# A change to a kernel

A Trainium2 kernel in raw Bass for eight cores. Each change is traced through the code before it is run; then its result is given, and at the end why.

## The inputs

From the reference program:

~~~python
kernel_name = 'mk_vit_tower_postln_d1_tok_img256_r4_b70ae5'
~~~

The reference program's inputs, by name, type and shape, before any split over the cores:

~~~text
x: float32 [128, 64, 64, 3]
L0_tok_fc0_w: float32 [3, 32]
L0_tok_fc0_b: float32 [32]
L0_tok_sw0: float32 [32, 32, 20, 20]
L0_tok_cw0: float32 [32, 32]
L0_tok_cb0: float32 [32]
L0_tok_sw1: float32 [32, 32, 20, 20]
L0_tok_cw1: float32 [32, 32]
L0_tok_cb1: float32 [32]
L0_tok_sw2: float32 [32, 32, 20, 20]
L0_tok_cw2: float32 [32, 32]
L0_tok_cb2: float32 [32]
L0_tok_sw3: float32 [32, 32, 20, 20]
L0_tok_cw3: float32 [32, 32]
L0_tok_cb3: float32 [32]
L0_tok_fc1_w: float32 [32, 64]
L0_tok_fc1_b: float32 [64]
L0_tok_fc2_w: float32 [64, 1]
L0_tok_fc2_b: float32 [1]
L0_attn_Wk: float32 [64, 64]
L0_attn_Wv: float32 [64, 64]
L0_attn_Wr: float32 [64, 64]
L0_attn_Wo: float32 [64, 64]
L0_attn_Wk_ffn: float32 [64, 256]
L0_attn_Wv_ffn: float32 [256, 64]
L0_attn_Wr_ffn: float32 [64, 64]
L0_attn_g1: float32 [64]
L0_attn_b1: float32 [64]
L0_attn_g2: float32 [64]
L0_attn_b2: float32 [64]
L0_attn_spatial_decay: float32 [64]
L0_attn_spatial_first: float32 [64]
L0_ffn_W1: float32 [64, 256]
L0_ffn_b1: float32 [256]
L0_ffn_Wg: float32 [256, 8]
L0_ffn_bg: float32 [8]
L0_ffn_Wd: float32 [8, 256, 64]
L0_ffn_bd: float32 [8, 64]
~~~

## The kernel

This version passes the check below. Parts that the changes do not touch are left out, as marked.

~~~python
from contextlib import ExitStack
import numpy as np
import concourse.bass as bass
from concourse import mybir
F32 = mybir.dt.float32
ALU = mybir.AluOpType
ACT = mybir.ActivationFunctionType
AX = mybir.AxisListType
B, HW, CH, MODES, LAYERS = 128, 64, 32, 20, 4
G = 16
CORES = B // G
PAIRS, QUADS = G // 2, G // 4
J = 4
OCTS = PAIRS // J
OCT = 2 * HW * HW
KR = 2 * MODES
HID, E = 256, 8
T64, CT = HW, HW
TOK, TILES = G * HW // 2, G * HW // 128
TAIL_W = (("ident", 128), ("wk", 128), ("wv", 128), ("wr", 128), ("wo", 128), ("wr_f", 128), ("wk_f", 2 * HID), ("w1", 2 * HID),
          ("wv_f", 2 * CT), ("wg", 2 * E), ("wd", 2 * E * CT), ("b1m", 2), ("bd", TOK), ("bg", TILES * E), ("rank", TILES * E),
          ("g1", 1), ("b1", 1), ("g2", 1), ("b2", 1), ("decay", 1), ("first", 1), ("eps", 1))
TAIL_WORDS = sum(words for name, words in TAIL_W)
NEG = -1e38
FC2_COLS = 15 + 32
FC = 128 + FC2_COLS
W_MODES = list(range(0, MODES, 2)) + list(range(1, MODES, 2))
def dft_tables():
    k, n = np.arange(MODES), np.arange(HW)
    ang = 2 * np.pi * np.outer(n, k) / HW
    cos, sin = np.cos(ang) / 8, np.sin(ang) / 8
    over_w = np.zeros((J, HW // 2, 2, 2, MODES // 2, 2, 2))
    over_h = np.zeros((2, HW, 4 * KR))
    h6 = over_h.reshape(2, HW, 2, 2, MODES, 2)
    back_h = np.zeros((128, 2, HW))
    rows = back_h[:2 * KR].reshape(2, 4, 2, 5, 2, HW)
    back_w = np.zeros((128, 2, HW))
    twice = np.where(k == 0, 1.0, 2.0)[:, None]
    for i in range(2):
        h6[i, :, 0, 0, :, i], h6[i, :, 0, 1, :, i] = cos, -sin
        h6[i, :, 1, 0, :, i], h6[i, :, 1, 1, :, i] = sin, cos
        rows[0, :, i, :, i], rows[1, :, i, :, i] = cos.T.reshape(4, 5, HW), -sin.T.reshape(4, 5, HW)
        back_w[64 * i:64 * i + MODES, i], back_w[64 * i + 32:64 * i + 32 + MODES, i] = (twice * cos.T)[W_MODES], (-twice * sin.T)[W_MODES]
    for i in range(J):
        for odd in range(2):
            over_w[i, :, odd, 0, :, i // 2, i % 2], over_w[i, :, odd, 1, :, i // 2, i % 2] = cos[:32, odd::2], -sin[:32, odd::2]
    real = back_h.reshape(128, 128)
    imag = np.zeros((128, 128))
    imag[:KR], imag[KR:2 * KR] = -real[KR:2 * KR], real[:KR]
    return {"t_over_w": over_w.reshape(128, J * KR), "t_over_h": over_h.reshape(128, 4 * KR),
            "t_back_h": np.concatenate([real, imag], axis=1),
            "t_back_w": back_w.reshape(128, 128),
            "t_quads": np.repeat(np.eye(4), CH, axis=0)}
def build(nc, t, out):
    with ExitStack() as ctx:
        def sem(name):
            return ctx.enter_context(nc.semaphore(name))
        MODE_WORDS = CH // 2 * KR * G + 2 * 5 * MODES * CH
        fc0_w = ctx.enter_context(nc.sbuf_tensor("fc0_parts", [128, 256], F32))[:, :]
        WORDS = 53208 - 256 - MODE_WORDS
        arena = ctx.enter_context(nc.sbuf_tensor("arena", [128, WORDS], F32))
        with nc.sbuf_tensor("modes", [128, MODE_WORDS], F32) as modes:
            pass
        parts = ctx.enter_context(nc.sbuf_tensor("parts", [128, MODE_WORDS], F32))
        ps = ctx.enter_context(nc.psum_tensor("ps", [128, 8, 512], F32))
        top = [0]
        def take(n):
            top[0] += n
            assert top[0] <= WORDS, top
            return arena[:, top[0] - n:top[0]]
        over_w, over_h, back_h, back_w = take(J * KR), take(4 * KR), take(256), take(128)
        cwb = take(129)
        cw, cb = cwb[:, 0:128], cwb[:, 128:129]
        biases = take(3)
        fc0_b, fc1_b, fc2_b = (biases[:, i:i + 1] for i in range(3))
        x = take(OCTS * OCT)
        TW = 4096
        T = [take(TW), take(TW)]
        F2 = T[0]
        gel = [T[0][:, 1024 * i:1024 * i + 1024] for i in range(4)]
        Xt = take(3 * 1280 + 256)
        Z = arena[:, top[0] - 8192:top[0]]
        xin = [Z[:, 4096 * o:4096 * o + 4096] for o in range(OCTS)]
        VR = 128
        VROWS = 2 * MODES * CH + 32
        Y = modes[:, 0:CH // 2 * KR * G]
        V = [Y[:, VROWS * qd:VROWS * qd + VROWS] for qd in range(QUADS)]
        SW = 5 * 8 * CH
        stage = take(SW)
        stage_last = Y[:, 6656:6656 + SW]
        SF = 5 * MODES * CH
        S = modes[:, MODE_WORDS - 2 * SF:MODE_WORDS - SF]
        W = [take(8 * 128) for a in range(5)] + [Y[:, a * 1024:(a + 1) * 1024] for a in range(5)]
        W_ALL = arena[:, top[0] - 5 * 1024:top[0]]
        fc0_raw, fc_raw = modes[:, MODE_WORDS - 256:MODE_WORDS], S[:, 0:FC]
        ht = S[:, 512:1024]
        fc2_w = fc_raw[:, 128:FC]
        fc1_w = fc_raw[:, 0:128]
        x0_parts = [parts[:, i:i + 512] for i in (8192, 8704, 9216, 9728, 7168, 7680)]
        halves = [modes[:, MODE_WORDS - 2 * SF + 1024 * i:MODE_WORDS - 2 * SF + 1024 * i + 1024] for i in range(6)]
        quads = take(4)
        idle = W[0][:, 0:512]
        zero = take(1)
        X0_PARTS = (0, 1, 2, 3, 4, 5, 6, 7, 14, 15)
        X_PIECES = [(0, 1024 * i, 1024 * i + 1024) for i in range(4)] + [(1, 0, 2048), (1, 2048, 3072), (1, 3072, 4096)]
        NCONST = 4
        consts, biases_loaded, quads_loaded, layer_w = (sem(n) for n in ("consts", "biases_loaded", "quads_loaded", "layer_w"))
        gated = sem("gated")
        xin_loaded = [sem(f"xin_loaded{i}") for i in range(len(X_PIECES))]
        fc0_loaded, fc0_cut, fc0_split, fc0_ps, x_dve = (sem(n) for n in ("fc0_loaded", "fc0_cut", "fc0_split", "fc0_ps", "x_dve"))
        xin_zeroed, idle_ready, xch_sb, xch_dve, xcl_sb, xcl_pool = (
            sem(n) for n in ("xin_zeroed", "idle_ready", "xch_sb", "xch_dve", "xcl_sb", "xcl_pool"))
        x_ready = sem("x_ready")
        halves_sb, halves_dve, t_sb, y_ps, y_sb = (sem(n) for n in ("halves_sb", "halves_dve", "t_sb", "y_ps", "y_sb"))
        f2_ps, f2_sb, xt_sb = sem("f2_ps"), sem("f2_sb"), sem("xt_sb")
        staged, w_spread, a_spread = [sem(f"staged{i}") for i in range(3)], sem("w_spread"), sem("a_spread")
        mix_ps, s_sb = sem("mix_ps"), sem("s_sb")
        v_loaded = [sem(f"v_loaded{i}") for i in range(QUADS)]
        z_ps, z_dve, z_act, o_ps = sem("z_ps"), sem("z_dve"), sem("z_act"), sem("o_ps")
        fc_loaded = sem("fc_loaded")
        fc1_ps, g_sb, fc2_ps, ht_sb = (sem(n) for n in ("fc1_ps", "g_sb", "fc2_ps", "ht_sb"))
        tp_ps = sem("tp_ps")
        tail_loaded, stored, dve_step, var_in, std_in = (sem(n) for n in ("tail_loaded", "stored", "dve_step", "var_in", "std_in"))
        ln_in, hT_sb, kvr_ps, y_in, wo_ps = sem("ln_in"), sem("hT_sb"), sem("kvr_ps"), sem("y_in"), sem("wo_ps")
        kf_ps, r2_ps, relu_sb, kk_sb, vf_ps = sem("kf_ps"), sem("r2_ps"), sem("relu_sb"), sem("kk_sb"), sem("vf_ps")
        w1_ps, hid_sb, hid_lo_sb, wd_split, lg_ps = (sem(n) for n in ("w1_ps", "hid_sb", "hid_lo_sb", "wd_split", "lg_ps"))
        prod_sb, ex_ps, gates_in, gT_ps, gT_sb = sem("prod_sb"), sem("ex_ps"), sem("gates_in"), sem("gT_ps"), sem("gT_sb")
        bd_ps, bd_sb, v_in, sig_sb, scan_in = sem("bd_ps"), sem("bd_sb"), sem("v_in"), sem("sig_sb"), sem("scan_in")
        top_in, past_in, p_in, exp_sb, logits_in = sem("top_in"), sem("past_in"), sem("p_in"), sem("exp_sb"), sem("logits_in")
        centred, summed, prod_act = sem("centred"), sem("summed"), sem("prod_act")
        pool_y, x1_in, hx_in, out_ready = sem("pool_y"), sem("x1_in"), sem("hx_in"), sem("out_ready")
        block = ctx.enter_context(nc.Block())
        def bank(i):
            return ps[:, i, :]
        Y_RING, F2_RING, S_RING, Z_RING = (2, 3, 6, 7), (4, 5, 1, 7), (0, 2, 3, 6), (2, 3, 1, 0)
        OUT_PAIRS = (4, 6)
        HID_RING, EX_RING, TP_BANKS = (0, 1, 2, 4), (3, 5, 6), ((0, 7), (6, 0), (6, 0))
        WARM_FIRST = 4
        WARM = (3, 1, 11, 3, 1, 4, 1, 1)
        FC1_PAIRS, FC2_BANK = (0, 4, 6), 2
        def fc_block(n):
            return G * (n % 2) + n // 2
        def fc_x(n):
            return x[own(n), 512 * fc_block(n // 2):512 * fc_block(n // 2) + 512]
        def own(n):
            return slice(64 * (n % 2), 64 * (n % 2) + 64)
        def r(ap):
            return ap.bitcast(mybir.dt.float32r)
        def bank8(i):
            return ps[:, i, :].rearrange("p (h w) -> p h w", h=8)
        def x_piece(c):
            o, c0 = divmod(512 * c, 4096)
            return [i for i, (a, b0, b1) in enumerate(X_PIECES) if a == o and b0 <= c0 < b1][0]
        def load_x(eng, pieces):
            for i in pieces:
                o, c0, c1 = X_PIECES[i]
                if o == 0 or c0 >= 512 * (X0_PARTS[8] - 8):
                    src = t["x"][o, :, c0:c1].rearrange("(o p) f -> o p f", o=1)
                    eng.dma_start(xin[o][:, c0:c1], src.to_broadcast([4, 32, c1 - c0])).then_inc(xin_loaded[i], 16)
                else:
                    eng.wait_ge(xin_zeroed, i - 3)
                    eng.dma_start(xin[1][0:32, c0:c1], t["x"][1, :, c0:c1]).then_inc(xin_loaded[i], 16)
        def xcols(c, i):
            o, k = divmod(c, 8)
            return x[:, o * OCT:(o + 1) * OCT].rearrange("p (h i w) -> p i h w", h=HW, i=2)[:, i, 8 * k:8 * k + 8, :]
        ACT_SPREADS = {7: 4, 12: 6}
        POOL_SPREADS = {n: i + 1 for i, n in enumerate(n for n in range(15) if n not in ACT_SPREADS)}
# ... lines 168 to 170 left out
        def x0_part(c):
            return x0_parts[c % 4 if c < 8 else 4 + X0_PARTS.index(c) - 8]
        def fc0_bank(p, i):
            return ((2 * p + 2) % 8 if p < FC0_FIRST else (0, 4)[p % 2]) + i
        def x0_done(p):
            return 3 * (p + 1) // 2 if p % 2 else 3 * p // 2 + 2
        def fc0_products(c):
            return 2 * FC0_ORDER.index(c) + 2
        def x_rows(l, u, hh):
            if l:
                return (l - 1) * 32 + 24 + 16 * (u // 2) + 8 * (hh + 1)
            b = 8 * (u // 2) + 4 * hh
            return x0_done(max(FC0_ORDER.index(c) for c in range(b, b + 4)))
        def half_sums(eng, ops, l, q, done):
            e, u, hh, odd = l * 16 + q, q // 4, q // 2 % 2, q % 2
            if e >= 6:
                eng.wait_ge(t_sb, e - 5)
            eng.wait_ge(x_ready, x_rows(l, u, hh))
            src = x[:, u // 2 * OCT:(u // 2 + 1) * OCT].rearrange(
                "p (h i v w) -> p i v h w", h=HW, i=2, v=2)[:, u % 2, :, 32 * hh:32 * hh + 32, :]
            ops.tensor_tensor(halves[e % 6].rearrange("p (h w) -> p h w", w=32), src[:, 0], src[:, 1],
                              ALU.subtract if odd else ALU.add).then_inc(done, 1)
        def spread(n, by_act=False):
            tt, a = divmod(n, 5)
            Q = 4 if tt < 2 else 2
            dst = W[n % 10].rearrange("p (m q f) -> p m q f", m=8, q=4)[:, :, 0:Q]
            src = (stage, stage, stage_last)[tt][:, a * 256:(a + 1) * 256].rearrange("p (m o f) -> p m o f", m=8, o=1)
            if by_act:
                for q in range(Q):
                    nc.scalar.activation(dst[:, :, q], src[:, :, 0], ACT.Identity,
                                         scale=quads[:, q:q + 1]).then_inc(a_spread, 1)
                return
            own = quads[:, 0:Q].rearrange("p (o q u) -> p o q u", o=1, u=1)
            nc.gpsimd.tensor_tensor(dst, src.to_broadcast([128, 8, Q, CH]), own.to_broadcast([128, 8, Q, CH]),
                                    ALU.mult).then_inc(w_spread, 1)
        def s_part(s, tt, a):
            return s[:, a * 640:a * 640 + 640].rearrange("p (o y) -> p o y", o=CH)[:, :, 8 * tt:min(8 * tt + 8, MODES)]
        def z_step(n):
            qd, k = divmod(n, 8)
            dst = Z[0:VR, :].rearrange("p (h r o) -> p h r o", h=HW, r=J)[:, :, qd % 2::2]
            return dst[:, :, :, 4 * k:4 * k + 4], bank(Z_RING[n % 4])[0:VR, :].rearrange("p (o r h) -> p h r o", o=4, r=2)
        def load_v(eng, qd, i):
            for kr in range(2):
                p0 = 8 * kr + 4 * (qd // 2) + 2 * i + qd % 2
                src = S[p0:p0 + 113:16, :].rearrange("p (a f) -> p a f", a=5)
                c0 = i * MODES * CH
                eng.dma_start(V[qd][KR * kr:KR * kr + KR, c0:c0 + MODES * CH], src).then_inc(v_loaded[qd], 16)
        tail_w = W_ALL[:, 0:TAIL_WORDS]
        c0, cut = 0, {}
        for name, words in TAIL_W:
            cut[name] = tail_w[:, c0:c0 + words]
            c0 += words
        bufs = [x[:, TOK * i:TOK * i + TOK] for i in range(2 * G)]
        (dev, hT, decay_t, v_sb, r_sb, top_now, carry_e, new_e, past_e, now_e,
# ... lines 225 to 228 left out
        PROD, POOL_SUMS = (E + 1) * CT, TILES - 2
        ACT_PRODUCTS = (3, 6)
# ... lines 231 to 236 left out
        gT = Z[:, PROD * TILES + 640:PROD * TILES + 768]
        def starts(ap):
            return ap.rearrange("p (q t) -> p q t", t=T64)[:, :, 0:1]
        def by_row(ap):
            return ap.rearrange("p (m h) -> p h m", h=4)
        def by_tile(ap):
            return ap.rearrange("p (h m) -> p h m", h=4)
        def part(ap, h):
            return ap[:, 128 * h:128 * h + 128]
        def products(n):
            acts = len([m for m in ACT_PRODUCTS if m <= n])
            return (prod_act, acts) if n in ACT_PRODUCTS else (prod_sb, n + 1 - acts)
        def gated_tile(n):
            return 2 * (n % 4) + n // 4
        def tail_tensor(pe):
            mm = nc.tensor.matmul
            def keep_warm(n):
                for _ in range(n):
                    mm(bank(3), cut["ident"], cut["wd"][:, 0:TOK], start=True, stop=True)
            def turn(i, src):
                for h in range(4):
                    pe.wait_ge(ln_in, 2 * i + h // 2 + 1)
                    ins = nc.tensor.transpose(part(bank(TP_BANKS[i][h // 2]), h % 2), part(src, h), cut["ident"])
                    if h % 2:
                        ins.then_inc(tp_ps, 1)
            def hidden(w, filled):
                for i in range(2):
                    for m in range(2):
                        c = HID * i + 128 * m
                        mm(bank(HID_RING[2 * i + m]), cut[w][:, c:c + 128], hT, start=True, stop=True).then_inc(filled, 1)
            pe.wait_ge(tail_loaded, 16)
            keep_warm(WARM[0])
# ... lines 269 to 271 left out
            for b, w in ((1, "wk"), (2, "wv"), (4, "wr")):
                mm(bank(b), cut[w], hT, start=True, stop=True).then_inc(kvr_ps, 1)
            keep_warm(WARM[2])
            pe.wait_ge(y_in, 1)
            for h in range(4):
                mm(part(bank(5), h), by_row(past_p)[:, h], cut["wo"], start=True, stop=True).then_inc(wo_ps, 1)
            keep_warm(WARM[3])
            turn(1, dev)
# ... lines 280 to 282 left out
            for h in range(4):
                mm(part(bank(7), h), part(hT, h), cut["wr_f"], start=True, stop=True).then_inc(r2_ps, 1)
            for i in range(2):
                pe.wait_ge(kk_sb, 2 * i + 2)
# ... lines 287 to 308 left out
            for n in range(TILES):
# ... lines 310 to 321 left out
                if n == 1:
# ... lines 323 to 325 left out
                    pe.wait_ge(gT_sb, 1)
                    mm(bank(1), gT[0:64, :], cut["bd"][0:64, :], start=False, stop=True).then_inc(bd_ps, 1)
        def tail_scalar(act):
            tables = [0]
            def table(f):
                nc.scalar.activation(spare[:, tables[0]:tables[0] + 1], cut["eps"], f)
                tables[0] += 1
            def norm(i):
                act.wait_ge(var_in, i + 1)
                nc.scalar.activation(rstd, mv.rearrange("p (k s) -> p k s", s=2)[:, :, 1], ACT.Sqrt,
                                     bias=cut["eps"]).then_inc(std_in, 1)
            def turned(i, dst, gain=1.0, bias=0.0):
                for k in range(2):
                    act.wait_ge(tp_ps, 2 * i + k + 1)
                    src = bank(TP_BANKS[i][k])[:, 0:256].rearrange("p (h m) -> p h m", h=2)
                    nc.scalar.activation(dst[:, 2 * k:2 * k + 2], src, ACT.Identity, scale=gain, bias=bias).then_inc(hT_sb, 1)
            act.wait_ge(tail_loaded, 16)
            table(ACT.Sqrt)
# ... lines 344 to 348 left out
            for i, ap in enumerate((carry_e, new_e, now_e)):
                act.wait_ge(scan_in, i + 1)
                nc.scalar.activation(ap, ap, ACT.Exp).then_inc(exp_sb, 1)
            act.wait_ge(past_in, 1)
            nc.scalar.activation(past_e, past_e, ACT.Exp).then_inc(exp_sb, 1)
# ... lines 354 to 368 left out
            for f in range(4):
                act.wait_ge(w1_ps, f + 1)
                nc.scalar.activation(hid[:, TOK * f:TOK * f + TOK], bank(HID_RING[f]), ACT.Gelu,
                                     bias=cut["b1m"][:, f % 2:f % 2 + 1]).then_inc(hid_sb, 1)
            table(ACT.Exp)
            act.wait_ge(logits_in, 1)
# ... lines 375 to 417 left out
        def tail_vector(dve):
            steps, norms = [0], [0]
            def step(ins):
                steps[0] += 1
                ins.then_inc(dve_step, 1)
                dve.wait_ge(dve_step, steps[0])
            tt, stt = nc.vector.tensor_tensor, nc.vector.scalar_tensor_tensor
            reduce = nc.vector.tensor_reduce
            def tile(ap, k):
                return ap[:, CT * k:CT * k + CT]
            def moments(src, k):
                return nc.vector.bn_stats(bn[:, 6 * k:6 * k + 6], tile(src, k))
            def aggregate(k):
                return nc.vector.bn_aggr(mv[:, 2 * k:2 * k + 2], bn[:, 6 * k:6 * k + 6])
            def tiles(ap):
                return ap.rearrange("p (k c) -> p k c", c=CT)
            def normalise(src, dst, done):
                norms[0] += 1
                dve.wait_ge(var_in, norms[0])
                means = mv.rearrange("p (k s) -> p k s", s=2)[:, :, 0:1]
                tt(tiles(dst), tiles(src), means.to_broadcast([128, TILES, CT]), ALU.subtract).then_inc(centred, 1)
                dve.wait_ge(std_in, norms[0])
                step(nc.vector.reciprocal(rstd, rstd))
                dve.wait_ge(centred, norms[0])
                for i in range(2):
                    half, k = dst[:, TOK // 2 * i:TOK // 2 * (i + 1)], slice(TILES // 2 * i, TILES // 2 * (i + 1))
                    scale = rstd[:, k].rearrange("p (k o) -> p k o", o=1).to_broadcast([128, TILES // 2, CT])
                    tt(tiles(half), tiles(half), scale, ALU.mult).then_inc(done, 1)
            def layer_norm(src, dst, done):
                for k in range(TILES):
                    ins = moments(src, k)
                step(ins)
                for k in range(TILES):
                    ins = aggregate(k)
                ins.then_inc(var_in, 1)
                normalise(src, dst, done)
# ... lines 454 to 501 left out
            for f in range(4):
# ... lines 503 to 505 left out
                tt(r(hid_lo[:, c]), hid[:, c], hid_hi[:, c], ALU.subtract).then_inc(hid_lo_sb, 1)
            def te(ap):
                return ap.rearrange("p (k e) -> p k e", e=E)
            def over_e(ap):
                return ap.rearrange("p (k o) -> p k o", o=1).to_broadcast([128, TILES, E])
            dve.wait_ge(lg_ps, 1)
# ... lines 512 to 523 left out
            def product(n):
                k = gated_tile(n)
                dve.wait_ge(ex_ps, n + 1)
                tt(prod[k][:, CT:PROD].rearrange("p (e c) -> p e c", e=E), bank(EX_RING[n % 3]).rearrange("p (e c) -> p e c", e=E),
                   gate[:, E * k:E * k + E].rearrange("p (e o) -> p e o", o=1).to_broadcast([128, E, CT]),
                   ALU.mult).then_inc(prod_sb, 1)
            def expert_sum(n):
                k = gated_tile(n)
                dve.wait_ge(bd_sb, 1)
                if n < POOL_SUMS:
                    dve.wait_ge(summed, n + 1)
                else:
                    dve.wait_ge(*products(n))
                m = 1 + (E // 2 if n < POOL_SUMS else E)
                step(reduce(tile(moe, k), prod[k][:, 0:CT * m].rearrange("p (e c) -> p c e", e=m), AX.X, ALU.add))
                step(moments(moe, k))
                return aggregate(k)
# ... lines 541 to 552 left out
        def _(pool):
# ... lines 554 to 569 left out
            def fold(l, quarters):
                for q in quarters:
                    half_sums(pool, nc.gpsimd, l, q, halves_sb)
# ... lines 573 to 577 left out
            for l in range(LAYERS):
# ... lines 579 to 586 left out
                if l + 1 < LAYERS:
                    pool.wait_ge(staged[0], l * 16 + 32)
                    for n in range(5):
                        spread(n)
                    for qd in range(QUADS):
                        pool.wait_ge(v_loaded[qd], 64 * (l + 1))
                    fold(l + 1, range(16))
            tail_gpsimd(pool)
        @block.sync
        def _(sp):
            load_x(sp, range(1))
            sp.dma_start(fc0_raw, t["fc0_w"]).then_inc(fc0_loaded, 16)
            load_x(sp, range(1, 7))
            for dst, name in ((over_w, "t_over_w"), (over_h, "t_over_h"),
                              (back_h, "t_back_h"), (back_w, "t_back_w")):
                sp.dma_start(dst, t[name]).then_inc(consts, 16)
            sp.dma_start(stage, t["sw"][0, 0:128]).then_inc(staged[0], 16)
            sp.wait_ge(w_spread, 5)
            sp.dma_start(stage, t["sw"][0, 128:256]).then_inc(staged[1], 16)
            for l in range(LAYERS):
                sp.wait_ge(x_ready, l * 32 + 24)
                sp.dma_start(cwb, t["cwb"][l]).then_inc(layer_w, 16)
                sp.wait_ge(f2_ps, l * 12 + 12)
                sp.dma_start(stage_last[0:64, :], t["sw"][l, 256:320]).then_inc(staged[2], 16)
                sp.wait_ge(s_sb, l * 15 + 15)
                load_v(sp, 0, 0)
                for qd in range(1, QUADS):
                    for i in range(2):
                        load_v(sp, qd, i)
                sp.wait_ge(w_spread, l * 13 + 13)
                if l + 1 < LAYERS:
# ... lines 618 to 622 left out
            sp.dma_start(tail_w, t["tail_w"]).then_inc(tail_loaded, 16)
            for qd in range(QUADS):
                sp.wait_ge(v_loaded[qd], 64 * LAYERS)
            sp.dma_start(fc_raw, t["fc_w"]).then_inc(fc_loaded, 16)
            for i in range(2):
                c = slice(TOK // 2 * i, TOK // 2 * (i + 1))
                sp.wait_ge(out_ready, i + 1)
                sp.dma_start(out[:, c], res[:, c]).then_inc(stored, 16)
            sp.wait_ge(stored, 32)
        @block.tensor
        def _(pe):
            mm = nc.tensor.matmul
            pe.wait_ge(idle_ready, 1)
            for n in range(WARM_FIRST):
                mm(bank(1), idle[:, 0:128], idle, start=True, stop=True)
            pe.wait_ge(fc0_split, 2)
            def fc0(p):
                c = FC0_ORDER[p]
                if p >= 4:
                    pe.wait_ge(x_ready, x0_done(p - (4 if p < FC0_FIRST else 2)))
                if c < 8:
                    pe.wait_ge(xcl_sb, c + 1)
# ... lines 645 to 648 left out
                for i in range(2):
                    w = slice(128 * i, 128 * i + 128)
                    lhsT, rhs = ((r(fc0_w[:, w]), r(x0_part(c))) if c in X0_PARTS else
                                 (fc0_raw[:, w], xin[1][:, 512 * (c - 8):512 * (c - 8) + 512]))
                    mm(bank(fc0_bank(p, i)), lhsT, rhs, start=True, stop=True).then_inc(fc0_ps, 1)
            for p in range(FC0_FIRST):
                fc0(p)
            for l in range(LAYERS):
                pe.wait_ge(consts, 16 * NCONST)
                for u in range(4):
                    pe.wait_ge(t_sb, l * 16 + 4 * (u + 1))
                    for k in range(8):
                        n = 8 * u + k
                        if n in (0, 2):
                            pe.wait_ge(x_ready, (l * 32 + (24 if n else 21)) if l else x0_done(10 if n else 12))
                        if n >= 4:
                            pe.wait_ge(y_sb, l * 32 + n - 3)
                        for c in range(2):
                            o = bank(Y_RING[n % 4])[:, 160 * c:160 * c + 160].rearrange("p (x v m) -> p x v m", x=2, v=2)
                            for odd in range(2):
                                for p in range(0, 128, 64):
                                    c0 = odd * 2048 + (2 * k + c) * 128
                                    m = mm(o[p:p + 64, :, odd], T[u % 2][:, c0 + p // 64:c0 + 128:2], over_w[:, 80 * odd:80 * odd + 80],
                                           start=True, stop=True)
                        m.then_inc(y_ps, 1)
                        if l == 0 and n < 8 * OCTS - FC0_FIRST:
                            fc0(FC0_FIRST + n)
                for n in range(12):
                    tt, k = divmod(n, 4)
                    M = 128 if tt < 2 else 64
                    if tt == 0:
# ... lines 680 to 682 left out
                    for c in range(4):
                        for ri in range(2):
                            for p in range(0, M, 64):
                                c0 = ((4 * k + c) * 2 + ri) * MODES * G + tt * 128 + p
                                m = mm(bank(F2_RING[n % 4])[p:p + 64, 2 * KR * c:2 * KR * c + 2 * KR], Y[:, c0:c0 + 64],
                                       over_h[:, 2 * KR * ri:2 * KR * ri + 2 * KR], start=ri == 0, stop=ri == 1)
                    m.then_inc(f2_ps, 1)
                for n in range(15):
                    tt, a = divmod(n, 5)
                    P = 128 if tt < 2 else 64
                    pe.wait_ge(xt_sb, l * 3 + tt + 1)
                    if n in ACT_SPREADS:
                        pe.wait_ge(a_spread, l * 6 + ACT_SPREADS[n])
                    else:
                        pe.wait_ge(w_spread, l * 13 + POOL_SPREADS[n])
                    if n >= 4:
                        pe.wait_ge(s_sb, l * 15 + n - 3)
                    for b in range(4):
                        for k2 in range(2):
                            c0 = tt * 1280 + (5 * b + a) * 64
                            lhsT = Xt[0:P, c0 + 32 * k2:c0 + 32 * k2 + 32]
                            o = bank(S_RING[n % 4])[32 * b:32 * b + 32, 0:2 * P].rearrange("p (q k o) -> p q k o", k=2, o=CH)
                            c1 = (2 * b + k2) * 128
                            m = mm(o[:, :, k2], lhsT, W[n % 10][0:P, c1:c1 + P], start=True, stop=True)
                    m.then_inc(mix_ps, 1)
                def back_over_h(qd, steps=range(8)):
                    pe.wait_ge(v_loaded[qd], 64 * (l + 1))
                    for k in steps:
                        n = 8 * qd + k
                        if n >= 4:
                            pe.wait_ge(z_act if n % 2 else z_dve, l * 16 + n // 2 - 1)
                        for c in range(4):
                            for part in range(4):
                                i, rr = divmod(part, 2)
                                c0 = i * MODES * CH + (4 * k + c) * MODES
                                m = mm(bank(Z_RING[n % 4])[32 * part:32 * part + 32, 128 * c:128 * c + 128],
                                       V[qd][:, c0:c0 + 32], back_h[:, 128 * rr:128 * rr + 128], start=True, stop=True)
                        m.then_inc(z_ps, 1)
                def channels(n):
                    for i in range(2):
                        mm(bank8(OUT_PAIRS[n % 2] + i), cw, xcols(n, i), start=True, stop=False)
                def finish(o):
                    pe.wait_ge(z_dve, l * 16 + 8 * (o + 1))
                    pe.wait_ge(z_act, l * 16 + 8 * (o + 1))
                    for k in range(8):
                        n = 8 * o + k
                        if k >= 2:
                            pe.wait_ge(x_ready, l * 32 + 24 + 2 * n - 2)
                            channels(n)
                        for h in range(8):
                            z0 = (8 * k + h) * 128
                            for i in range(2):
                                q = slice(64 * i, 64 * i + 64)
                                m = mm(bank(OUT_PAIRS[n % 2] + i)[:, 64 * h:64 * h + 64], Z[q, z0:z0 + 128],
                                       back_w[q, q], start=False, stop=h == 7)
                        m.then_inc(o_ps, 2)
                pe.wait_ge(layer_w, l * 16 + 16)
                channels(0)
                pe.wait_ge(s_sb, l * 15 + 15)
                channels(1)
                back_over_h(0)
                back_over_h(1)
                back_over_h(2, range(4))
                finish(0)
                pe.wait_ge(x_ready, l * 32 + 24 + 14)
                channels(8)
                back_over_h(2, range(4, 8))
                back_over_h(3)
                pe.wait_ge(x_ready, l * 32 + 24 + 16)
                channels(9)
                finish(1)
            def fc2(n):
                v, half = divmod(n, 2)
                q, b = 2 * half + v % 2, v // 2
                pe.wait_ge(g_sb, v + 1)
                ins = mm(bank(FC2_BANK)[32 * q:32 * q + 32, :], fc2_w[:, 15 - b:47 - b], gel[v % 4][:, 512 * half:512 * half + 512],
                         start=b == 0, stop=b == G - 1)
                if half:
                    ins.then_inc(fc2_ps, 1)
            pe.wait_ge(fc_loaded, 16)
            for v in range(2 * G):
                if v < 3:
                    pe.wait_ge(x_ready, (148, 150, 152)[v])
                else:
                    pe.wait_ge(g_sb, v - 2)
                for half in range(2):
                    ins = mm(bank(FC1_PAIRS[v % 3] + half), fc1_w[own(half)], fc_x(2 * v + half), start=True, stop=True)
                ins.then_inc(fc1_ps, 1)
                if v % 2 and v >= 3:
                    for m in range(2 * v - 6, 2 * v - 2):
                        fc2(m)
            for n in range(4 * G - 4, 4 * G):
                fc2(n)
            tail_tensor(pe)
        @block.scalar
        def _(act):
            act.wait_ge(biases_loaded, 16)
            def x0(p):
                for i in range(2):
                    if i and p in DVE_X0.values():
                        continue
                    if p - 1 in DVE_X0.values():
                        act.wait_ge(x_dve, list(DVE_X0.values()).index(p - 1) + 1)
                    act.wait_ge(fc0_ps, 2 * p + i + 1)
                    ins = nc.scalar.activation(xcols(FC0_ORDER[p], i), bank8(fc0_bank(p, i)), ACT.Identity, bias=fc0_b)
                    if i == 0 or p % 2:
                        ins.then_inc(x_ready, 1)
            for p in range(FC0_FIRST):
                x0(p)
            for l in range(LAYERS):
                act.wait_ge(consts, 16 * NCONST)
                if l:
                    act.wait_ge(w_spread, l * 13)
                for n in range(32):
                    u, k = divmod(n, 8)
                    act.wait_ge(y_ps, l * 32 + n + 1)
                    dst = Y[:, k * 1280:(k + 1) * 1280].rearrange("p (k i w) -> p k i w", i=2, w=8)
                    src = bank(Y_RING[n % 4])[:, 0:320].rearrange("p (k i w) -> p k i w", i=2, w=2)
                    nc.scalar.activation(dst[:, :, :, 2 * u:2 * u + 2], src, ACT.Identity).then_inc(y_sb, 1)
                    if l == 0 and n < 8 * OCTS - FC0_FIRST:
                        x0(FC0_FIRST + n)
                act.wait_ge(quads_loaded, 16)
                act.wait_ge(staged[1], l * 16 + 16)
                act.wait_ge(f2_ps, l * 12 + 10)
                spread(7, by_act=True)
                act.wait_ge(staged[2], l * 16 + 16)
                act.wait_ge(mix_ps, l * 15 + 3)
                spread(12, by_act=True)
                act.wait_ge(s_sb, l * 15 + 15)
                load_v(act, 0, 1)
                act.wait_ge(layer_w, l * 16 + 16)
                for n in range(16):
                    if n % 8 == 0:
                        for m in range(2 * n + 1, 2 * n + 16, 2):
                            act.wait_ge(z_ps, l * 32 + m + 1)
                            dst, src = z_step(m)
                            nc.scalar.activation(dst, src, ACT.Identity).then_inc(z_act, 1)
                    act.wait_ge(o_ps, l * 32 + 2 * n + 2)
                    b = OUT_PAIRS[n % 2]
                    dst = x[:, 1024 * n:1024 * n + 1024].rearrange("p (h i w) -> p h i w", i=2, w=HW)
                    src = ps[:, b:b + 2, :].rearrange("p i (h w) -> p h i w", w=HW)
                    nc.scalar.activation(dst, src, ACT.Gelu, bias=cb).then_inc(x_ready, 2)
            for v in range(2 * G):
                act.wait_ge(fc1_ps, v + 1)
                if v >= 4:
                    act.wait_ge(fc2_ps, v - 3)
                pair = ps[:, FC1_PAIRS[v % 3]:FC1_PAIRS[v % 3] + 2, :].rearrange("p b f -> p (b f)")
                nc.scalar.activation(gel[v % 4], pair, ACT.Gelu, bias=fc1_b).then_inc(g_sb, 1)
            tail_scalar(act)
        @block.vector
        def _(dve):
            nc.vector.memset(idle, 0.0).then_inc(idle_ready, 1)
            for o, c0, c1 in X_PIECES[4:6]:
                nc.vector.memset(xin[o][:, c0:c1], 0.0).then_inc(xin_zeroed, 1)
            dve.wait_ge(fc0_loaded, 16)
            nc.vector.tensor_copy(r(fc0_w), fc0_raw).then_inc(fc0_cut, 1)
            dve.wait_ge(fc0_cut, 1)
            for q in (1, 3):
                p = slice(32 * q, 32 * q + 32)
                nc.vector.tensor_tensor(r(fc0_w[p]), fc0_raw[p], fc0_w[p], ALU.subtract).then_inc(fc0_split, 1)
            def turn(l, u, quarter):
                e = l * 16 + 4 * u + quarter
                hh, odd = divmod(quarter, 2)
                if l == 0 and odd:
                    dve.wait_ge(halves_dve, e // 2 + 1)
                else:
                    dve.wait_ge(halves_sb, e - 7 if l else e // 2 + 1)
                src = halves[e % 6].rearrange("p (h w) -> p h w", w=32)
                dst = T[u % 2][:, 2048 * odd:2048 * odd + 2048].rearrange(
                    "p (c h e) -> p h c e", h=HW, e=2)[:, 32 * hh:32 * hh + 32]
                nc.vector.transpose(dst, src).then_inc(t_sb, 1)
            def fold_and_turn(u, hh):
                half_sums(dve, nc.vector, 0, 4 * u + 2 * hh + 1, halves_dve)
                turn(0, u, 2 * hh)
                turn(0, u, 2 * hh + 1)
            def x0(p):
                dve.wait_ge(biases_loaded, 16)
                dve.wait_ge(fc0_ps, 2 * p + 2)
                nc.vector.tensor_scalar(xcols(FC0_ORDER[p], 1), bank8(fc0_bank(p, 1)), fc0_b, None, ALU.add).then_inc(x_dve, 1)
            for c in range(8):
                if c in DVE_HIGH:
# ... lines 864 to 877 left out
            for l in range(LAYERS):
                for u in range(1, 4):
                    if u == 1 and l:
                        dve.wait_ge(x_ready, l * 32 + 24)
                    if u >= 2:
                        dve.wait_ge(y_ps, l * 32 + 8 * (u - 1))
# ... lines 884 to 889 left out
                for n in range(12):
                    tt, k = divmod(n, 4)
                    M = 128 if tt < 2 else 64
                    if n == 8:
                        dve.wait_ge(xt_sb, l * 3 + 1)
                    dve.wait_ge(f2_ps, l * 12 + n + 1)
                    c0 = tt % 2 * 1280
                    dst = F2[0:M, c0:c0 + 1280].rearrange("p (k g c) -> p k g c", g=CH // 2, c=2)
                    src = bank(F2_RING[n % 4])[0:M, 0:8 * KR].rearrange("p (g k c) -> p k g c", g=4, c=2)
                    nc.vector.tensor_copy(dst[:, :, 4 * k:4 * k + 4], src).then_inc(f2_sb, 1)
                    if k == 3:
                        dve.wait_ge(f2_sb, l * 12 + n + 1)
                        dst = Xt[0:M, tt * 1280:(tt + 1) * 1280].rearrange("p (x k r i) -> p r x k i",
                                                                           x=MODES, k=4, r=2)
                        for ri in range(2):
                            m = nc.vector.transpose(dst[:, ri], F2[0:M, c0 + 640 * ri:c0 + 640 * ri + 640])
                        m.then_inc(xt_sb, 1)
                dve.wait_ge(xt_sb, l * 3 + 3)
                for n in range(15):
                    tt, a = divmod(n, 5)
                    w = 256 if tt < 2 else 128
                    dve.wait_ge(mix_ps, l * 15 + n + 1)
                    src = bank(S_RING[n % 4])[:, 0:w].rearrange("p (y o) -> p o y", o=CH)
                    nc.vector.tensor_copy(s_part(S, tt, a), src).then_inc(s_sb, 1)
                dve.wait_ge(w_spread, l * 13 + 13)
                dve.wait_ge(a_spread, l * 6 + 6)
                for n in range(32):
                    if n % 2 == 0:
                        if n == 16:
                            dve.wait_ge(o_ps, l * 32 + 16)
                        dve.wait_ge(z_ps, l * 32 + n + 1)
                        dst, src = z_step(n)
                        nc.vector.tensor_copy(dst, src).then_inc(z_dve, 1)
                if l + 1 < LAYERS:
                    for quarter in range(4):
# ... lines 925 to 929 left out
def twice(a):
    n = a.shape[1]
    d = np.zeros((128, 2 * n), a.dtype)
    d[:64, :n], d[64:, n:] = a, a
    return d
def tail_weights(a):
    A, F = "L0_attn_", "L0_ffn_"
    halves = lambda w: w.reshape(2, 128, -1).transpose(1, 0, 2).reshape(128, -1)
    column = lambda v: np.tile(v, 2).reshape(128, 1)
    bd = np.zeros((128, TOK), a[F + "bd"].dtype)
    for k in range(TILES):
        bd[E * k:E * k + E, CT * k:CT * k + CT] = a[F + "bd"]
    w = {"ident": np.eye(128, dtype=np.float32), "wk": twice(a[A + "Wk"]), "wv": twice(a[A + "Wv"]), "wr": twice(a[A + "Wr"]),
# ... lines 943 to 945 left out
         "bg": np.tile(a[F + "bg"], (128, TILES)),
         "rank": np.tile(np.arange(E, 0, -1).astype(np.float32), (128, TILES)),
# ... lines 948 to 950 left out
    return np.concatenate([w[name] for name, words in TAIL_W], axis=1)
def laid_out(inputs):
# ... lines 953 to 957 left out
    F = a["x"].dtype
    d["fc0_w"] = np.zeros((128, 256), F)
    for q, i, j in np.ndindex(4, 2, J):
        row, col = 32 * q + 12 * i + 3 * j, 128 * i + CH * j
# ... lines 962 to 974 left out
    d["fc_b"] = np.stack([np.tile(a["L0_tok_fc0_b"], 4), np.tile(a["L0_tok_fc1_b"], 2),
# ... lines 976 to 981 left out
def kernel(**inputs):
    import concourse.bacc as bacc
    from concourse.bass_utils import run_bass_kernel_spmd
    nc = bacc.Bacc("TRN2", target_bir_lowering=False, num_devices=1)
    in_maps = laid_out(inputs)
    t = {k: nc.dram_tensor(k, v.shape, F32, kind="ExternalInput").ap() for k, v in in_maps[0].items()}
    out = nc.dram_tensor("out", (128, TOK), F32, kind="ExternalOutput").ap()
    build(nc, t, out)
    r = run_bass_kernel_spmd(nc, in_maps, core_ids=list(range(CORES)))
    h = np.stack([r.results[c]["out"] for c in range(CORES)])
    return h.reshape(CORES, 2, OCTS, 2, 16, 4, 2, CT).transpose(0, 2, 1, 3, 6, 4, 5, 7).reshape(B, HW, CT)
~~~

## The check

Each version is built for the chip and then run in the instruction-level simulator with its race detector on. The run must end, and the outputs must be finite and agree with the reference within bounds. A version can fail by a data race, a semaphore race, a deadlock, NaN or inf, wrong values, a read of memory that it has not written, or a refusal by the build. The simulator fills memory that was never written with NaN and refuses most reads of bytes that still belong to an earlier tile.

## Change 1, to the kernel above

~~~diff
--- before.py
+++ after.py
@@ -47,8 +47,9 @@
     real = back_h.reshape(128, 128)
     imag = np.zeros((128, 128))
     imag[:KR], imag[KR:2 * KR] = -real[KR:2 * KR], real[:KR]
+    crossed = lambda a: np.concatenate([a[:, HW:], a[:, :HW]], axis=1)
     return {"t_over_w": over_w.reshape(128, J * KR), "t_over_h": over_h.reshape(128, 4 * KR),
-            "t_back_h": np.concatenate([real, imag], axis=1),
+            "t_back_h": np.concatenate([real, imag, crossed(real), crossed(imag)], axis=1),
             "t_back_w": back_w.reshape(128, 128),
             "t_quads": np.repeat(np.eye(4), CH, axis=0)}
 def build(nc, t, out):
@@ -68,7 +69,7 @@
             top[0] += n
             assert top[0] <= WORDS, top
             return arena[:, top[0] - n:top[0]]
-        over_w, over_h, back_h, back_w = take(J * KR), take(4 * KR), take(256), take(128)
+        over_w, over_h, back_h, back_w = take(J * KR), take(4 * KR), take(512), take(128)
         cwb = take(129)
         cw, cb = cwb[:, 0:128], cwb[:, 128:129]
         biases = take(3)
@@ -133,7 +134,7 @@
         def bank(i):
             return ps[:, i, :]
         Y_RING, F2_RING, S_RING, Z_RING = (2, 3, 6, 7), (4, 5, 1, 7), (0, 2, 3, 6), (2, 3, 1, 0)
-        OUT_PAIRS = (4, 6)
+        OUT_RING = (4, 5, 6, 7)
         HID_RING, EX_RING, TP_BANKS = (0, 1, 2, 4), (3, 5, 6), ((0, 7), (6, 0), (6, 0))
         WARM_FIRST = 4
         WARM = (3, 1, 11, 3, 1, 4, 1, 1)
@@ -713,43 +714,46 @@
                             pe.wait_ge(z_act if n % 2 else z_dve, l * 16 + n // 2 - 1)
                         for c in range(4):
                             for part in range(4):
-                                i, rr = divmod(part, 2)
-                                c0 = i * MODES * CH + (4 * k + c) * MODES
+                                c0 = part // 2 * MODES * CH + (4 * k + c) * MODES
                                 m = mm(bank(Z_RING[n % 4])[32 * part:32 * part + 32, 128 * c:128 * c + 128],
-                                       V[qd][:, c0:c0 + 32], back_h[:, 128 * rr:128 * rr + 128], start=True, stop=True)
+                                       V[qd][:, c0:c0 + 32], back_h[:, 128 * part:128 * part + 128], start=True, stop=True)
                         m.then_inc(z_ps, 1)
                 def channels(n):
-                    for i in range(2):
-                        mm(bank8(OUT_PAIRS[n % 2] + i), cw, xcols(n, i), start=True, stop=False)
+                    for step in range(2):
+                        for i in range(2):
+                            for a in range(2):
+                                m = n + (a + step) % 2
+                                rows, cols = slice(64 * a, 64 * a + 64), slice(64 * (a ^ i), 64 * (a ^ i) + 64)
+                                src, dst = (ap.rearrange("p (h i w) -> p i h w", i=2, w=HW)[:, i] for ap in (
+                                    x[rows, 512 * m:512 * m + 512], bank(OUT_RING[m % 4])[cols, :]))
+                                mm(dst, cw[rows, rows], src, start=step == 0, stop=False)
                 def finish(o):
                     pe.wait_ge(z_dve, l * 16 + 8 * (o + 1))
                     pe.wait_ge(z_act, l * 16 + 8 * (o + 1))
-                    for k in range(8):
-                        n = 8 * o + k
-                        if k >= 2:
-                            pe.wait_ge(x_ready, l * 32 + 24 + 2 * n - 2)
+                    for k in range(16):
+                        n = 16 * o + k
+                        if k >= 4 and k % 2 == 0:
+                            pe.wait_ge(x_ready, l * 32 + 24 + n - 2)
                             channels(n)
-                        for h in range(8):
-                            z0 = (8 * k + h) * 128
-                            for i in range(2):
-                                q = slice(64 * i, 64 * i + 64)
-                                m = mm(bank(OUT_PAIRS[n % 2] + i)[:, 64 * h:64 * h + 64], Z[q, z0:z0 + 128],
-                                       back_w[q, q], start=False, stop=h == 7)
-                        m.then_inc(o_ps, 2)
+                        for h in range(4):
+                            z0 = (4 * k + h) * 128
+                            m = mm(bank(OUT_RING[n % 4])[:, 128 * h:128 * h + 128], Z[0:VR, z0:z0 + 128],
+                                   back_w[0:VR, :], start=False, stop=h == 3)
+                        m.then_inc(o_ps, 1)
                 pe.wait_ge(layer_w, l * 16 + 16)
                 channels(0)
                 pe.wait_ge(s_sb, l * 15 + 15)
-                channels(1)
+                channels(2)
                 back_over_h(0)
                 back_over_h(1)
                 back_over_h(2, range(4))
                 finish(0)
                 pe.wait_ge(x_ready, l * 32 + 24 + 14)
-                channels(8)
+                channels(16)
                 back_over_h(2, range(4, 8))
                 back_over_h(3)
                 pe.wait_ge(x_ready, l * 32 + 24 + 16)
-                channels(9)
+                channels(18)
                 finish(1)
             def fc2(n):
                 v, half = divmod(n, 2)
@@ -811,17 +815,15 @@
                 act.wait_ge(s_sb, l * 15 + 15)
                 load_v(act, 0, 1)
                 act.wait_ge(layer_w, l * 16 + 16)
-                for n in range(16):
-                    if n % 8 == 0:
-                        for m in range(2 * n + 1, 2 * n + 16, 2):
+                for n in range(32):
+                    if n % 16 == 0:
+                        for m in range(n + 1, n + 16, 2):
                             act.wait_ge(z_ps, l * 32 + m + 1)
                             dst, src = z_step(m)
                             nc.scalar.activation(dst, src, ACT.Identity).then_inc(z_act, 1)
-                    act.wait_ge(o_ps, l * 32 + 2 * n + 2)
-                    b = OUT_PAIRS[n % 2]
-                    dst = x[:, 1024 * n:1024 * n + 1024].rearrange("p (h i w) -> p h i w", i=2, w=HW)
-                    src = ps[:, b:b + 2, :].rearrange("p i (h w) -> p h i w", w=HW)
-                    nc.scalar.activation(dst, src, ACT.Gelu, bias=cb).then_inc(x_ready, 2)
+                    act.wait_ge(o_ps, l * 32 + n + 1)
+                    nc.scalar.activation(x[:, 512 * n:512 * n + 512], bank(OUT_RING[n % 4]), ACT.Gelu,
+                                         bias=cb).then_inc(x_ready, 1)
             for v in range(2 * G):
                 act.wait_ge(fc1_ps, v + 1)
                 if v >= 4:
~~~

### Trace

1. The hunks in order.
 - `dft_tables`: `t_back_h` grows from 256 to 512 columns with `crossed(real)` and `crossed(imag)`.
 - `take(512)` for `back_h`, so later arena offsets move by 256 words.
 - `OUT_PAIRS = (4, 6)` becomes `OUT_RING = (4, 5, 6, 7)`.
 - `back_over_h`: parts 2 and 3 read the crossed tables.
 - `channels`: eight 64-row matmuls over two banks and two blocks of `x`.
 - `finish`: 16 steps per oct, K=128, `o_ps` by 1.
 - The calls become `channels(0)`, `(2)`, `(16)`, `(18)`.
 - ScalarE: 32 Gelu steps of 512 columns, `x_ready` by 1.

2. Space. `MODE_WORDS` = 10240 + 6400 = 16640, and `WORDS` = 53208 - 256 - 16640 = 36312. The takes are 160+160+512+128+129+3 = 1092, x 16384, T 8192, Xt 4096, stage 1280, W 5120, quads 4 and zero 1, giving 36169. That is 145248 B, 572 B less than the limit. `Z` is still T[1] with Xt, because it is cut from `top[0]`. The DMA of `t_back_h` fills all 512 columns, and `pe.wait_ge(consts, 16 * NCONST)` covers it.

3. Meaning of the tables. `back_h` columns are (r, h) with 64 h each, and `crossed` swaps r. Part 0 is real for i=0, 1 is imag for i=0, 2 is crossed real for i=1 and 3 is crossed imag for i=1. `z_step` places r at `qd % 2::2` of four positions, so for i=1 position j becomes j^2: the partition halves of the result exchange.

4. Does the channel product land in the same place? For source half a and column half i, the destination is `cols = 64 * (a ^ i)`. With i=0 it stays; with i=1 half 0 goes to 64..127 and half 1 to 0..63. This matches step 3. `cw[rows, rows]` is enough if `cw` is four equal 32-channel blocks. Its construction is in omitted lines of `laid_out`, but x has partitions (image, channel) and the bias is one per partition, so the old K=128 product had to be block diagonal.

5. Does the exchange survive the next layer? The forward path treats each (i, half) image slot alike, and the mixing weights carry no image index. Each layer therefore moves the i=1 slots by one exchange. `LAYERS` is 4, so slots go 0→1→0→1→0 and fc1 reads the original layout. This closes on an even count.

6. `finish` columns. x is (h, i, w), 128 words per h. `bank[:, 128*h:128*h+128]` takes `back_w[0:128, :]`, whose rows 64i have values only in column half i. For n=0, z0 runs 0, 128, 256, 384; for k=15, (60+h)*128 ends at 8064+128 = 8192. Padding rows meet zeros of `back_w`, and they are finite products that the old K=64 form also multiplied by zero. ScalarE then copies bank layout (h, i, w) straight into `x[:, 512n:512n+512]`, where `channels` reads the same block.

7. Accumulation bits in bank n of `channels(n)`. Step 0, a=0: i=0 writes partitions 0..63, i=0 columns, start; i=1 writes 64..127, i=1 columns, start. The Trainium skill (PSUM page) says that such a start clears the bank only on the quadrants written. So after step 0 the low half has bits on i=0 columns alone, the high half on i=1 columns alone. Step 1, a=1: i=0 goes to 64..127 on i=0 columns, bits clear, overwrite; i=1 goes to 0..63 on i=1 columns, bits clear, overwrite. Bank n+1 is the mirror. All 512 columns × 128 partitions are then set, and `finish` adds with start=False. No second start hits a live quadrant before the bank is evacuated.

8. Ring reuse against ScalarE. `channels(n)` for even k>=4 writes banks n%4 and (n+1)%4, last read by Gelu n-4 and n-3. The latter brings `x_ready` to l*32+24+n-2, exactly the wait. For n=4 the wait is 24+2; for n=14, 24+12. `channels(16)` writes banks 4 and 5, read by Gelu 12 and 13: count 14, matched. `channels(18)` needs Gelu 14 and 15: count 16, matched. In finish(1), n=20 waits 24+18 and n=30 waits 24+28. Banks 6 and 7 at `channels(2)` follow `s_sb` l*15+15, as `channels(1)` did. Reads of x blocks n and n+1 precede the `o_ps` that Gelu n waits for.

9. Counters. `o_ps` rises 32 per layer as before. VectorE's wait at `l * 32 + 16` equals all of finish(0). ScalarE reaches n=16 after waiting for o_ps l*32+16 at n=15, so rewriting Z there is ordered. Its m runs 1..15 and then 17..31, the old sets. `x_rows` counts 8 per 32 rows: 8 Gelu steps of 4 rows. fc1 waits 150 for banks 4 and 5 (Gelu 29: 120+30) and 152 for 6 and 7, both still exact. Gelu n needs `o_ps` n+1, while PE at k=4 needs Gelu 0 and 1, whose products are already issued; no cycle.

10. Do two row tiles meet in one bank? The order in `channels(n)`, as (row, col, bank), is: (0,0,n), (64,64,n+1), (0,64,n), (64,0,n+1), then (0,0,n+1), (64,64,n), (0,64,n+1), (64,0,n). Inside a step the row tiles use different banks. At the boundary, matmul 4 (row tile 64) and matmul 5 (row tile 0) both write bank n+1, partitions 0..63, with no semaphore between them. The Trainium skill calls this a PSUM collision on silicon. The addresses are disjoint columns (i=1 against i=0), and the PE starts and completes matmuls in program order, so no value depends on it. The old code kept one row tile per bank (`OUT_PAIRS[n % 2] + i`). This stays open as the real exposure: a detector that treats row tiles as unordered would report it.

11. Operand legality. lhsT is [64, 64] at partitions 0 or 64, rhs is [64, 4, 64] at the same start, and dst starts at 0 or 64 inside one bank with 256 columns. dst and rhs have matching shapes. The name `part` remains an integer in `back_over_h`, and `step` is local.

12. Weighing. Layout, bits, ring, counters and space all close by numbers. The riskiest access is the step boundary of step 10. It touches disjoint bytes in PE program order, and a data race (B) would follow only if the detector models row tiles separately. The forecast is a pass, with that reservation.

Verdict before the run: it passes the check (chance of passing: 64 in 100).

### Result

The version failed with a data race.

~~~text
PsumBankConflict: PSUM bank conflict (core 0): PE WRITE(ps) and the earlier PE WRITE(ps) both use PSUM bank 5, partitions 0-31, and nothing orders them: the earlier instruction is PE instruction #576 and engine PE is only synchronized with PE instructions through #540. PSUM collision: two Tensor Engine matmuls from different row tiles (stationary operands at SBUF partitions 64 and 0, tiling mode 64x64) write the same PSUM bank quadrant (partitions 0-63 and 0-63) without ordering. The PE array runs different row tiles of one tiling mode concurrently; on trn2 this is NRT error 1004 (PSUM_COLLISION) at 4 or more fp32 columns per matmul and silently wrong sums at 1-2 columns.
Prior Instruction I-1207 :  PE Matmult out=[dt.float32@ps_set+2624:[[4096, 64], [128, 4], [1, 64]]] in=[dt.float32@arena_set+2325636:[[36312, 64], [128, 4], [1, 64]], dt.float32@arena_set+2324992:[[36312, 64], [1, 64]]] start_tensor_calc=True stop_tensor_calc=False tile_size=(64, 64) tile_position=(64, 0) 
Current Instruction I-1208 :  PE Matmult out=[dt.float32@ps_set+2560:[[4096, 64], [128, 4], [1, 64]]] in=[dt.float32@arena_set+1604:[[36312, 64], [128, 4], [1, 64]], dt.float32@arena_set+960:[[36312, 64], [1, 64]]] start_tensor_calc=False stop_tensor_calc=False tile_size=(64, 64) tile_position=(0, 0) 
~~~

## Trying a fix

Step 10 found it: I-1207 and I-1208 are matmuls 4 and 5 of `channels(0)`, row tiles 64 and 0, both writing bank 5, partitions 0-63, at ps offsets 2624 and 2560. Contracting K=128 with block-diagonal `cw` leaves one row tile and needs no semaphore.

~~~diff
--- before.py
+++ after.py
@@ -720,12 +720,11 @@
                         m.then_inc(z_ps, 1)
                 def channels(n):
-                    for step in range(2):
+                    for m in (n, n + 1):
                         for i in range(2):
                             for a in range(2):
-                                m = n + (a + step) % 2
                                 rows, cols = slice(64 * a, 64 * a + 64), slice(64 * (a ^ i), 64 * (a ^ i) + 64)
                                 src, dst = (ap.rearrange("p (h i w) -> p i h w", i=2, w=HW)[:, i] for ap in (
-                                    x[rows, 512 * m:512 * m + 512], bank(OUT_RING[m % 4])[cols, :]))
-                                mm(dst, cw[rows, rows], src, start=step == 0, stop=False)
+                                    x[:, 512 * m:512 * m + 512], bank(OUT_RING[m % 4])[cols, :]))
+                                mm(dst, cw[:, rows], src, start=i == 0, stop=False)
                 def finish(o):
                     pe.wait_ge(z_dve, l * 16 + 8 * (o + 1))
~~~

Every `channels` matmul now spans all 128 rows, as `finish` does, so no two row tiles meet in a bank. The i=0 pair starts both partition halves; the i=1 pair finds clear bits and overwrites its own columns. Blocks, banks, counts and space stay the same. The exchange needs zero off-diagonal blocks in `cw`, which the old K=128 product likely already required. The remaining risk is a second fault, in layout or order, that the first one hid. Chance of passing: 88 in 100.

The patched version passed the check.

The pass confirms that `channels` no longer puts two row tiles on one bank and quadrant; the patched version was not run on a chip. It cures the fault and keeps the exchange, the `OUT_RING` and the K=128 `finish`. It gives up the two row tiles running side by side. A semaphore between the two steps was another place. That `cw` is block diagonal rests on left-out lines, and the correct outputs bear it out.

## Why change 1 failed

The deciding rule is the one on the Trainium skill's PSUM page: two TensorE writes from different row tiles of one tiling mode into one bank × quadrant collide, even on disjoint columns, and software has to order them. With 256 columns per matmul this means error 1004, so a chip is harmed too. Before the change, `mm(bank8(OUT_PAIRS[n % 2] + i), cw, xcols(n, i), start=True, stop=False)` used all 128 rows and so had one row tile.

The trace in hindsight. Step 10 listed the right pair and rule, then set them aside with "the PE starts and completes matmuls in program order, so no value depends on it". Ordered starts and ends do not exclude overlap: matmuls on different row tiles start about 4 ns apart and run together. `mm(dst, cw[rows, rows], src, start=step == 0, stop=False)` carries no increment and no wait stands between its two steps, which settled the case before the run.

Step 12 repeats the error by making a data race depend on what the detector models, though the chip rule was already cited.

Step 7 is sound on the accumulation bits but does not touch concurrency. Step 2 has one slip: 36169 words are 144676 B, and 145248 B is the limit itself (36312 words); the margin of 572 B is right. The numbers of steps 8 and 9 recount correctly.

To carry over. When a full-height matmul is split into row tiles, list row tile, bank and output quadrants for each matmul in issue order. Writes from two row tiles of one tiling mode to the same bank × quadrant need a semaphore wait, direct or through a chain, or an explicit drain, that orders them, whatever columns they write and although the PE issues in order. Where the stationary operand is block diagonal, splitting only its columns keeps one row tile and avoids the question.
